# A change to a kernel

A Trainium2 kernel in raw Bass. Each change is traced through the code before it is run; then its result is given, and at the end why.

## The inputs

The reference program's inputs, by name, type and shape:

~~~text
x: float32 [3125, 128]
src: int32 [50000]
dst: int32 [50000]
edge_attr_4: float32 [50000, 4]
L0_gnn_enc_W: float32 [4, 128]
L0_gnn_enc_b: float32 [128]
L0_gnn_eW1: float32 [384, 256]
L0_gnn_eb1: float32 [256]
L0_gnn_eW2: float32 [256, 128]
L0_gnn_eb2: float32 [128]
L0_gnn_eg: float32 [128]
L0_gnn_ebeta: float32 [128]
L0_gnn_nW1: float32 [256, 256]
L0_gnn_nb1: float32 [256]
L0_gnn_nW2: float32 [256, 128]
L0_gnn_nb2: float32 [128]
L0_gnn_ng: float32 [128]
L0_gnn_nbeta: float32 [128]
~~~

## The kernel

This version passes the check below. Parts that the changes do not touch are left out, as marked.

~~~python
from contextlib import ExitStack
import concourse.bass as bass
from concourse import mybir
F32, F16, F8, I32 = mybir.dt.float32, mybir.dt.float16, mybir.dt.float8e4, mybir.dt.int32
ALU = mybir.AluOpType
ACT = mybir.ActivationFunctionType
AX = mybir.AxisListType
ds = bass.ds
P = 128
N, E = 3125, 50000
D, H, RAW, STEPS, EPS = 128, 256, 4, 4, 1e-5
TPG = 4
GE = TPG * P
G1 = -(-E // GE)
NT = -(-N // P)
NPAD = NT * P
# ... lines 17 to 19 left out
CH = 5
NCH = NT // CH
CW = CH * P
EP, EC = 125, 400
R = 4
R8 = 8
RE = 8
HOLD = 2
BIAS_ACT = True
R12 = 12
LAG = 4
EARLY = 4
SHIFTS = (16, 24, 32, 40, 48)
HALF_N = P // 2
# ... lines 34 to 44 stand in the diff
        def sb(name, shape, dt):
            return ctx.enter_context(nc.sbuf_tensor(name, shape, dt))
        def sem(name):
            return ctx.enter_context(nc.semaphore(name))
        def dram(name, shape, dt):
            return nc.dram_tensor(name, shape, dt, kind="Internal").ap()
        node_tables = dram("node_tables", [2, NPAD, 2 * H], F16)
        p_table, q_table = node_tables[0, :, :], node_tables[1, :, :]
        matrices = dram("matrices", [G2, P, GE // 2], F32)
        state = dram("state", [G2, P, TPG * 2 * D], F16)
# ... lines 55 to 62 stand in the diff
        idx_all = sb("idx_all", [P, G2, TPG], I32)
        rel_all = sb("rel_all", [P, TPG, P], F32)
# ... lines 65 to 69 left out
        part_cmp = sb("part_cmp", [P, 1], F32)
# ... lines 71 to 82 left out
        w_pq = sb("w_pq", [P, 2, H], F32)
# ... lines 84 to 87 left out
        p_bias = sb("p_bias", [P, H], F16)
# ... lines 89 to 91 left out
        beta_sum = sb("beta_sum", [P, 1], F32)
        ones16 = sb("ones16", [P, P], F16)
        ident16 = sb("ident16", [P, P], F16)
        ident32 = sb("ident32", [P, P], F32)
        node_iota = sb("node_iota", [P, P], F16)
# ... lines 97 to 102 stand in the diff
            a = cut[0]
            cut[0] += words
            assert cut[0] <= ARENA, cut[0]
            v = arena[:, a:a + words]
            return v if dt == F32 else v.bitcast(dt)
# ... lines 108 to 112 left out
        gu = [take(GE) for _ in range(R)]
        e_new = [take(GE) for _ in range(R)]
        rows_at = cut[0]
# ... lines 116 to 126 stand in the diff
        xf = [take(CW).rearrange("p (t f) -> p t f", t=CH) for _ in range(2)]
        stn = [take(8) for _ in range(2)]
# ... lines 129 to 136 left out
        cut[0] = 0
        pq = [take(2 * H, F16).rearrange("p (k s e) -> p k s e", s=2, k=2) for _ in range(CH)]
        cut[0] = rows_at
# ... lines 140 to 142 left out
        cut[0] = q_at
        un = take(CW).rearrange("p (t f) -> p t f", t=CH)
        cut[0] = 0
# ... lines 146 to 155 left out
        cut[0] = SCRATCH
# ... lines 157 to 159 left out
        s_int = take(GE, I32)
        rel16 = take(GE // 2, F16)
# ... lines 162 to 168 stand in the diff
        def gtake(words, dt=F32):
            a = gcut[0]
# ... lines 171 to 195 left out
        psum = ctx.enter_context(nc.psum_tensor("psum", [P, 8, 512], F32))
        def ps_h(k):
            return psum[:, 2 * k:2 * k + 2, :]
        def ps_v(k):
            return psum[:, 4 + k, :]
        ps_t = psum[:, 6, :].bitcast(F16)
        ps_e = psum[:, 6, :]
        ps_a = psum[:, 7, :]
        def nothing(*unused):
            pass
        class Sems:
            def __init__(self, prefix):
# ... lines 208 to 212 left out
        SU = Sems("setup")
        GS = Sems("general")
        Z = Sems("init")
        ES = Sems("edge")
        ND = Sems("node")
        fenced = sem("fenced")
        phase = sem("phase")
# ... lines 220 to 222 left out
        def fence(eng):
            eng.sem_inc(fenced, 1)
# ... lines 225 to 239 left out
        def setup_sp(sp):
            def load(dst, src, name="w"):
                sp.dma_start(dst, src).then_inc(SU(name), 16)
# ... lines 243 to 255 left out
            load(ng_row[:, :], ng.partition_broadcast(P), "w")
            load(nbeta_row[:, :], nbeta.partition_broadcast(P), "w")
# ... lines 258 to 263 stand in the diff
            sp.wait_ge(SU("zeroed"), 1)
# ... lines 265 to 271 stand in the diff
            load(x0_all[0:N - whole * P, whole, :], x_in[whole * P:N, :], "x")
            sp.wait_ge(SU("flag"), 1)
# ... lines 274 to 284 stand in the diff
            sp.wait_ge(SU("cols"), 4)
# ... lines 286 to 292 stand in the diff
            sp.dma_start(g_attr[0:EP, :, :], attr_in.rearrange("(p e) w -> p e w", p=EP).bitcast(I32)).then_inc(GS("in"), 16)
# ... lines 294 to 299 left out
            sp.sem_inc(GS("ready"), 1)
            sp.wait_ge(GS("sorted"), 1)
            sp.dma_start(g_all, records.rearrange("(g e) w -> g e w", e=GE)).then_inc(GS("back"), 16)
            sp.wait_ge(GS("attr"), 1)
            sp.dma_start(attr_p.rearrange("(g e) w -> g e w", e=GE).bitcast(I32), g_attr2).then_inc(GS("attr_out"), 16)
            sp.wait_ge(GS("attr_out"), 16)
        def setup_pool(pool):
# ... lines 307 to 309 left out
            pool.memset(ones16[:, :], 1.0).then_inc(SU("const"), 1)
            pool.memset(ident32[:, :], 0.0).then_inc(SU("ident"), 1)
# ... lines 312 to 324 left out
        def general_pool(pool):
# ... lines 326 to 331 left out
            def column_pair(j):
                for k in range(2):
                    if later(j):
                        pool.wait_ge(GS(f"put{k}"), 16 * j)
                    pool.tensor_copy(g_stage[k], g_rec[:, ds(2 * j + k, 1), :].rearrange("p a w -> p (a w)")).then_inc(GS("staged"), 1)
                    pool.tensor_copy(g_spos[k], g_pos[:, ds(2 * j + k, 1)]).then_inc(GS("staged"), 1)
# ... lines 338 to 346 left out
            pool.sem_inc(GS("sorted"), 1)
        def setup_dve(dve):
            chain = SU("dve")
            n = [0]
            def done(i):
                i.then_inc(chain, 1)
# ... lines 353 to 363 stand in the diff
            done(dve.memset(wide_col[:, :], 0.0))
# ... lines 365 to 386 left out
            dve.sem_inc(SU("width"), 1)
# ... lines 388 to 423 left out
            dve.tensor_copy(rel_all[:, :, 0:G2], psum[:, 2, :].rearrange("p (t g) -> p t g", t=TPG)[:, :, 0:G2]).then_inc(SU("cols"), 1)
# ... lines 425 to 428 left out
            dve.tensor_copy(win[0:1, 0:G2], psum[0:1, 0, 128:128 + G2]).then_inc(SU("cols"), 1)
            dve.tensor_scalar(half_win[0:1, :, 0:G2], psum[0:1, 0, 2 * P:4 * P].rearrange("a (h g) -> a h g", h=2)[:, :, 0:G2], 2.0, None, ALU.mult).then_inc(SU("cols"), 1)
# ... lines 431 to 437 left out
            enc = enc_bd[:, :, :].rearrange("a t f -> a (t f)")
# ... lines 439 to 474 left out
            def done(i):
                i.then_inc(c, 1)
                n[0] += 1
                dve.wait_ge(c, n[0])
# ... lines 479 to 512 left out
            dve.tensor_copy(g_attr2, g_all[:, :, 2:2 + RAW]).then_inc(GS("attr"), 1)
# ... lines 514 to 543 left out
        class Groups:
            U = R
            def __init__(self, S, lo, hi):
                self.S, self.lo, self.hi = S, lo, hi
            def loop(self, eng, body, back, ahead):
                U = self.U
# ... lines 550 to 571 left out
            def ring(self, g):
                return 16 * (g // R + 1)
# ... lines 574 to 585 left out
                def store_matrices(g):
                    if g not in here:
                        return
                    sp.wait_ge(S("oht"), count(g))
                    sp.wait_ge(S("oh"), count(g))
                    sp.dma_start(matrices[g, :, :], both0[g % R]).then_inc(S(f"oh{g % R}"), 16)
# ... lines 592 to 619 left out
                def turn(g):
                    if g not in here:
                        return
                    pe.wait_ge(S(f"at{g % R}"), ring(g))
                    if g - 2 in here:
                        pe.wait_ge(S("atlo"), count(g - 2))
                    pe.transpose(psum[0:TPG * RAW + 1, g % 2, 0:P], at_in[g % R], ident32[:, :]).then_inc(S("atT"), 1)
                def encode(g):
                    if g not in here:
                        return
                    pe.wait_ge(S("atlo"), count(g))
                    if g - 2 in here:
                        pe.wait_ge(S("enc"), count(g - 2))
                    pe.matmul(psum[:, 2 + g % 2, :], at16[g % 2][0:96, :], enc16[:, :],
                              start=True, stop=True).then_inc(S("encm"), 1)
# ... lines 635 to 672 left out
                def turned(g):
                    if g not in here:
                        return
                    act.wait_ge(S("atT"), count(g))
                    if g - 2 in here:
                        act.wait_ge(S("encm"), count(g - 2))
                    for row in (0, 32):
                        x = act.copy(at16[g % 2][row:row + TPG * RAW + 1, :], psum[0:TPG * RAW + 1, g % 2, 0:P])
                    x.then_inc(S("atc"), 1)
                def silu(g):
                    if g not in here:
                        return
                    act.wait_ge(S("encm"), count(g))
                    if g - R in here:
                        act.wait_ge(S("lo"), count(g - R))
                    act.activation(e0[g % R], psum[:, 2 + g % 2, :], ACT.Silu).then_inc(S("enc"), 1)
                def high(g):
                    if g not in here:
                        return
                    k = g % R
                    act.wait_ge(S("enc"), count(g))
                    if g - R in here:
                        act.wait_ge(S(f"st{k}"), ring(g - R))
                    act.copy(st0[k][:, 0, :], e0[k]).then_inc(S("hi"), 1)
# ... lines 697 to 718 left out
            def pool(self, pool):
                S, here, count = self.S, self.here, self.count
                for g in here:
                    k = g % R
                    pool.wait_ge(S("hi"), count(g))
                    pool.tensor_tensor(st0[k][:, 1, :], e0[k], st0[k][:, 0, :], ALU.subtract).then_inc(S("lo"), 1)
# ... lines 725 to 737 left out
                    dve.tensor_scalar(oht0[k], rel_b[k], part_cmp[:, :], None, ALU.is_equal, saturate=False).then_inc(S("oht"), 1)
# ... lines 739 to 773 left out
        I1, I2 = Init(Z, 0, G1, True), Init(Z, G1, G2, False)
        class Edge(Groups):
# ... lines 776 to 781 left out
            def ring(self, s, i, off, r=R):
                return s * len(range(off % r, self.per_step, r)) + i * (self.U // r) + off // r + 1
# ... lines 784 to 849 left out
            def pe_parts(self, pe, s):
                S, U = self.S, self.U
# ... lines 852 to 932 left out
            def act_parts(self, act, s):
                S, U = self.S, self.U
                c = lambda i, off: s * self.per_step + U * i + off + 1
                def silu(i, off):
                    if not self.has(i, off):
                        return
                    k2 = off % 2
                    act.wait_ge(S("h"), c(i, off))
                    if self.has(i, off - 2):
                        act.wait_ge(S("v"), c(i, off - 2))
                    act.activation(hh[k2], ps_h(k2), ACT.Silu).then_inc(S("hh"), 1)
                    act.activation(ps_h(k2), ps_h(k2), ACT.Silu).then_inc(S("h32"), 1)
# ... lines 945 to 958 left out
                def turned(i, off):
                    if not self.has(i, off):
                        return
                    k2 = off % 2
                    act.wait_ge(S("transposed"), c(i, off))
                    if self.has(i, off - 2):
                        act.wait_ge(S("h"), c(i, off - 2))
                    act.copy(eT[k2], ps_t[:, :].rearrange("c (k e) -> c k e", k=2)).then_inc(S("eT"), 1)
# ... lines 967 to 989 left out
            def dve_slots(self, dve, s):
                S, U = self.S, self.U
                c = lambda i, off: s * self.per_step + U * i + off + 1
                def low(i, off):
                    if not self.has(i, off):
                        return
                    k2 = off % 2
                    dve.wait_ge(S("hh"), c(i, off))
                    dve.wait_ge(S("h32"), c(i, off))
                    if self.has(i, off - 2):
                        dve.wait_ge(S("v"), c(i, off - 2))
                    dve.scalar_tensor_tensor(hl[k2], ps_h(k2), 1.0, hh[k2], ALU.mult, ALU.subtract).then_inc(S("hl"), 1)
# ... lines 1002 to 1056 left out
                    dve.tensor_tensor(agg[:, ds(w, P)], agg[:, ds(w, P)], ps_a[:, 0:P], ALU.add).then_inc(S("added"), 1)
# ... lines 1058 to 1083 left out
            def dve(self, dve, s):
                slot = self.dve_slots(dve, s)
                def body(i):
                    for j in range(self.U):
                        slot(i, j)
                self.loop(dve, body, back=LAG + 3, ahead=0)
        class Fast:
            def __init__(self, S):
                self.S = S
            def ring(self, n, r=R):
                return n // r + 1
            def gathered(self, n):
# ... lines 1096 to 1118 stand in the diff
                                     q_table.rearrange("n (s e) -> (n s) e", s=2)[ds(w, P), :]).then_inc(S(f"q{k}"), 16)
                def store(n):
                    sp.wait_ge(S("el"), n + 1)
# ... lines 1122 to 1135 stand in the diff
                        load_matrices(n)
                node(sp, s)
            def pool(self, pool, s):
                S = self.S
# ... lines 1140 to 1145 stand in the diff
                    for t in range(TPG):
                        if t == HOLD and n > R:
# ... lines 1148 to 1152 left out
            def pe(self, pe, s, node):
                S = self.S
                first, last = s * G1, (s + 1) * G1 - 1
# ... lines 1156 to 1162 stand in the diff
                    fence(pe)
                    for half in range(2):
# ... lines 1165 to 1170 left out
                    for t in range(TPG):
                        for half in range(2):
                            for p in range(2):
                                x = pe.matmul(ps_h(k2)[:, half, t * P:(t + 1) * P],
# ... lines 1175 to 1181 stand in the diff
                            x = pe.matmul(ps_h(k2)[:, half, :], w[:, cols], turned_in[n % RE][:, p, :],
                                          start=False, stop=w is w1_lo, skip_group_check=True)
                    x.then_inc(S("h"), 1)
                def output(n):
                    k2 = n % 2
                    if BIAS_ACT and n - first >= 2:
                        pe.wait_ge(S("seed"), n - 2 * s - 1)
# ... lines 1189 to 1194 stand in the diff
                        for half in range(2):
# ... lines 1196 to 1199 left out
                def turn_back(n):
# ... lines 1201 to 1208 left out
                    x.then_inc(S("turned"), 1)
                def node_sums(n):
                    if n < first:
                        return
# ... lines 1213 to 1229 stand in the diff
                    node_sums(n - LAG - 3)
                output(last)
                turn_back(last - 3)
                node_sums(last - 6)
# ... lines 1234 to 1239 left out
                pe.wait_ge(S("gu"), last + 1)
# ... lines 1241 to 1250 left out
                pe.wait_ge(S("added"), last + 1)
# ... lines 1252 to 1259 left out
            def act(self, act, s, node):
                S = self.S
                first, last = s * G1, (s + 1) * G1 - 1
                def silu(n):
                    k2 = n % 2
                    act.wait_ge(S("h"), n + 1)
                    if n >= 2:
                        act.wait_ge(S("v"), n - 1)
                    act.activation(hh[k2], ps_h(k2), ACT.Silu).then_inc(S("hh"), 1)
                    act.activation(ps_h(k2), ps_h(k2), ACT.Silu).then_inc(S("h32"), 1)
                def seed(n):
# ... lines 1271 to 1276 stand in the diff
                    k2, pair = n % 2, n // 2 % 2
# ... lines 1278 to 1287 left out
                def high(n):
# ... lines 1289 to 1292 left out
                    if n >= R:
                        act.wait_ge(S("sum"), n - R + 1)
                        if n - R < (STEPS - 1) * G1:
# ... lines 1296 to 1307 stand in the diff
                high(last - 3)
                node_hidden(1)
# ... lines 1310 to 1327 left out
            def dve(self, dve, s, node):
                S = self.S
                first, last = s * G1, (s + 1) * G1 - 1
                def here(n):
                    return first <= n <= last
                def low(n):
# ... lines 1334 to 1360 left out
                def scale(n, t):
# ... lines 1362 to 1364 left out
                    if t == 0:
                        dve.wait_ge(S("newton"), self.newton_base(n) + NEWTON_OPS)
                        dve.wait_ge(S("gu"), n + 1)
                        dve.wait_ge(S("turned"), n + 1)
# ... lines 1369 to 1374 left out
                def low_new(n):
# ... lines 1376 to 1379 left out
                    dve.scalar_tensor_tensor(st_out[k][:, 1, :], e_new[k], 1.0, st_out[k][:, 0, :],
                                             ALU.mult, ALU.subtract).then_inc(S("el"), 1)
# ... lines 1382 to 1384 left out
                def add_window(n, w):
                    if not here(n):
                        return
# ... lines 1388 to 1396 stand in the diff
                        add_window(n - LAG - 3, w)
# ... lines 1398 to 1405 left out
                    else:
# ... lines 1407 to 1410 left out
                        for t in range(TPG):
                            scale(n - LAG, t)
                        gains(n - 1)
# ... lines 1414 to 1419 stand in the diff
                        shift(SHIFTS.index(g))
                    if g - 4 in SHIFTS and node.final:
                        add_root(SHIFTS.index(g - 4))
                update(0, nothing)
                for g in range(G1 + 4, G1 + 6):
                    slot(first + g)
# ... lines 1426 to 1431 stand in the diff
                    last_norm(1)
                    update(3, nothing)
# ... lines 1434 to 1448 left out
        S1, S2 = Edge(ES, 0, G1, G2), Edge(ES, G1, G2, G2)
        F1 = Fast(ES)
        HALF = CW // 2
# ... lines 1452 to 1458 left out
        class Node:
# ... lines 1460 to 1470 left out
            def pe(self, pe, s):
                self.schedule(*self.pe_parts(pe, s))
            def act(self, act, s):
                hidden, output, tables, normalise = self.act_parts(act, s)
                self.schedule(hidden, output, lambda c: (tables(c), normalise(c)))
# ... lines 1476 to 1499 left out
            def pe_parts(self, pe, s):
                S = self.S
                def hidden(c):
# ... lines 1503 to 1505 left out
                    for j, (half, m) in enumerate(QUARTERS):
                        if 4 * c + j >= 2:
                            pe.wait_ge(S("act1"), 4 * a + j - 1)
                        cols = slice(c * CW + half * HALF, c * CW + (half + 1) * HALF)
# ... lines 1510 to 1512 left out
                def output(c, after):
# ... lines 1514 to 1518 left out
                    for t in range(CH):
                        pe.wait_ge(S("act1"), 4 * a + (2 if t < 2 else 4))
                        pe.matmul(ps_u(t), ones16[:, :], u_bias[:, :], start=True, stop=False, skip_group_check=True)
                        for k in range(2):
                            x = pe.matmul(ps_u(t), hN[c % 2][:, k, t * P:(t + 1) * P], nw2[:, k, :], start=False, stop=k == 1,
                                          skip_group_check=True)
# ... lines 1525 to 1552 left out
            def act_parts(self, act, s):
# ... lines 1554 to 1577 left out
                def tables(c):
# ... lines 1579 to 1581 left out
                    for part, tiles in enumerate((CH - 1, 1)):
                        act.wait_ge(S("xTp"), 2 * b + part + 1)
                        first = c * CW + part * (CH - 1) * P
# ... lines 1585 to 1601 left out
            def dve_parts(self, dve, s):
# ... lines 1603 to 1630 left out
                def last_norm(c):
# ... lines 1632 to 1634 left out
                    def done(n, x):
                        x.then_inc(S("final"), 1)
                        dve.wait_ge(S("final"), steps + n)
# ... lines 1638 to 1649 left out
                    dve.scalar_tensor_tensor(nmf[c % 2], bag[:, :, 0:1].rearrange("p t s -> p (t s)"), -1.0, nvf[c % 2],
                                             ALU.mult, ALU.mult).then_inc(S("centre"), 1)
                def low(c, t):
                    if not self.tables or c < 0:
                        return
                    _, b = self.counts(s, c)
                    dve.wait_ge(S("phi"), CH * b + t + 1)
                    dve.tensor_tensor(pq[t][:, :, 1, :], ps_p(t).rearrange("p (k h) -> p k h", k=2),
                                      pq[t][:, :, 0, :], ALU.subtract).then_inc(S("plo"), 1)
                return update, low, last_norm, shift, add_root
            def dve(self, dve, s):
                update, low, last_norm, shift, add_root = self.dve_parts(dve, s)
# ... lines 1662 to 1670 left out
        node_mid = Node(ND, True, True, False)
        node_end = Node(ND, True, False, True)
        def general_or_not(eng, then, otherwise=lambda: None):
            with eng.If(eng.value_load(flag[0:1, 0:1], min_val=0, max_val=1) > 0):
                then()
# ... lines 1676 to 1682 stand in the diff
            dve.wait_ge(k, s * 5 + 2)
            n = [s * 5 + 2]
            def done(i):
                i.then_inc(k, 1)
# ... lines 1687 to 1695 stand in the diff
                begin(eng, s)
                edges(eng, s)
                end_phase()
                eng.wait_ge(phase, 3 + 3 * s + 1)
# ... lines 1700 to 1702 left out
                eng.wait_ge(phase, 3 + 3 * s + 2)
# ... lines 1704 to 1709 stand in the diff
            if looped:
# ... lines 1711 to 1719 left out
        def _(sp):
# ... lines 1721 to 1774 stand in the diff
def kernel(**inputs):
# ... lines 1776 to 1780 left out
    arrays, args = {}, []
    for name in _INS:
        a = _np.ascontiguousarray(inputs[name])
# ... lines 1784 to 1789 stand in the diff
~~~

## The check

Each version is built for the chip and then run in the instruction-level simulator with its race detector on. The run must end, and the outputs must be finite and agree with the reference within bounds. A version can fail by a data race, a semaphore race, a deadlock, NaN or inf, wrong values, a read of memory that it has not written, or a refusal by the build. The simulator fills memory that was never written with NaN and refuses most reads of bytes that still belong to an earlier tile.

## Change 1, to the kernel above

~~~diff
--- before.py
+++ after.py
@@ -34,11 +34,11 @@
 HALF_E = GE // 2
 SORT = 15616
 SCRATCH = SORT + GE * 12
-ARENA = SCRATCH + 4400
+ARENA = SCRATCH + 5440
 RSQRT_SEED = float(0x5F3759DF)
 NEWTON = 3
 NEWTON_OPS = 2 + 3 * NEWTON
-def build_program(nc, x_in, src_in, dst_in, attr_in, enc_W, enc_b, eW1, eb1, eW2, eb2, eg, ebeta,
+def build_program(nc, attr_t, x_in, src_in, dst_in, attr_in, enc_W, enc_b, eW1, eb1, eW2, eb2, eg, ebeta,
                   nW1, nb1, nW2, nb2, ng, nbeta, out):
     ctx = ExitStack()
     with ctx:
@@ -55,8 +55,8 @@
         rel_rows = dram("rel_rows", [G2, GE], F16)
         attr_p = dram("attr_p", [G2 * GE, RAW], F32)
         records = dram("records", [G2 * GE, 8], I32)
-        agg = sb("agg", [P, NPAD], F32)
-        degree = sb("degree", [P, NPAD], F32)
+        agg_deg = sb("agg_deg", [P, 2, NPAD], F32)
+        agg, degree = agg_deg[:, 0, :], agg_deg[:, 1, :]
         x0_all = sb("x0_all", [P, NT, D], F32)
         x_all = sb("x_all", [P, NT, D], F32)
         xT_all = sb("xT_all", [P, NPAD], F32)
@@ -97,6 +97,7 @@
         part_iota = sb("part_iota", [P, 1], F32)
         enc_bd = sb("enc_bd", [TPG * RAW + 1, TPG, D], F32)
         enc16 = sb("enc16", [3 * 32, TPG * D], F16)
+        enc5 = sb("enc5", [RAW + 1, D], F32)
         arena = sb("arena", [P, ARENA], F32)
         cut = [0]
         def take(words, dt=F32):
@@ -116,11 +117,16 @@
         rows = [take(TPG * H, F16).rearrange("p (t c) -> p t c", t=TPG) for _ in range(R)]
         q_at = cut[0]
         q_win = [take(H, F16) for _ in range(R)]
+        eT_at = cut[0]
         eT = [take(GE, F16).rearrange("p (k e) -> p k e", k=2) for _ in range(2)]
+        cut[0] = eT_at
         turned_in = st_in
         both = [take(GE // 2) for _ in range(R12)]
         oh = [x[:, 0:GE // 4].bitcast(F8) for x in both]
         oht = [x[:, GE // 4:GE // 2].bitcast(F8) for x in both]
+        at5 = [take(GE) for _ in range(R)]
+        rel_w = [take(GE // 2, F16) for _ in range(R)]
+        e0f = [take(GE) for _ in range(2)]
         nv = [take(2 * TPG) for _ in range(2)]
         rs = [take(2 * TPG) for _ in range(2)]
         nt = [take(2 * TPG) for _ in range(2)]
@@ -162,7 +168,6 @@
         tmpw = take(GE)
         tmpv = take(GE)
         red = take(16)
-        zero = take(GE)
         cut[0] = 0
         gp = arena[:, 0:SORT]
         gcut = [0]
@@ -258,6 +263,8 @@
             for k in range(2):
                 load(nb1_col[:, k:k + 1], nb1[k * P:(k + 1) * P].rearrange("(p a) -> p a", a=1), "w")
             load(beta_col[:, :], ebeta.rearrange("(p a) -> p a", a=1), "w")
+            load(enc5[0:RAW, :], enc_W, "w")
+            load(enc5[RAW:RAW + 1, :], enc_b.rearrange("(a f) -> a f", a=1), "w")
             load(p_bias32[:, :], eb1.rearrange("(a f) -> a f", a=1), "w")
             load(tmpv[0:1, 2 * D:3 * D], eb2.rearrange("(a f) -> a f", a=1), "w")
             load(tmpv[0:1, 3 * D:4 * D], nb2.rearrange("(a f) -> a f", a=1), "w")
@@ -265,7 +272,7 @@
             for t in range(TPG):
                 load(enc_bd[t * RAW:(t + 1) * RAW, t, :], enc_W, "w")
                 load(enc_bd[TPG * RAW:TPG * RAW + 1, t, :], enc_b.rearrange("(a f) -> a f", a=1), "w")
-            sp.wait_ge(SU("xzero"), 2)
+            sp.wait_ge(SU("xzero"), 1)
             whole = N // P
             for t in range(0, whole, 4):
                 load(x0_all[:, t:t + 4, :], x_in[t * P:(t + 4) * P, :].rearrange("(t p) f -> p t f", p=P), "x")
@@ -274,11 +281,7 @@
             with sp.If(sp.value_load(flag[0:1, 0:1], min_val=0, max_val=1) > 0):
                 general_sp(sp)
             with sp.Else():
-                sp.dma_start(attr_p[0:E, :].rearrange("e w -> (e w)").rearrange("(a b) -> a b", a=100),
-                             attr_in.rearrange("e w -> (e w)").rearrange("(a b) -> a b", a=100)).then_inc(SU("attr"), 16)
-                sp.dma_start(attr_p[E:G1 * GE, :].rearrange("e w -> (e w)").rearrange("(a b) -> a b", a=16),
-                             zero[0:16, 0:(G1 * GE - E) * RAW // 16]).then_inc(SU("attr"), 16)
-                sp.wait_ge(SU("attr"), 32)
+                sp.nop()
             sp.wait_ge(SU("rel"), 1)
             sp.dma_start(rel_rows[:, :], rel16[0:G2, :]).then_inc(SU("relrow"), 16)
             sp.wait_ge(SU("relrow"), 16)
@@ -286,7 +289,7 @@
             sp.wait_ge(SU("weights"), 1)
             sp.wait_ge(SU("xcopy"), 1)
             sp.sem_inc(phase, 1)
-        NW = 16 * (16 + 2 * TPG)
+        NW = 16 * (18 + 2 * TPG)
         def general_sp(sp):
             sp.dma_start(g_dst[0:EP, :], dst_in.rearrange("(p e) -> p e", p=EP)).then_inc(GS("in"), 16)
             sp.dma_start(g_src[0:EP, :], src_in.rearrange("(p e) -> p e", p=EP)).then_inc(GS("in"), 16)
@@ -353,11 +356,10 @@
                 n[0] += 1
                 dve.wait_ge(chain, n[0])
             done(dve.memset(red, 0.0))
-            dve.memset(zero, 0.0).then_inc(SU("xzero"), 1)
             done(dve.memset(p_bias[:, :], 0.0))
             done(dve.memset(v_bias[:, :], 0.0))
             done(dve.memset(u_bias[:, :], 0.0))
-            done(dve.memset(degree[:, :], 0.0))
+            done(dve.memset(agg_deg[:, :, :], 0.0))
             dve.memset(x0_all[:, N // P, :], 0.0).then_inc(SU("xzero"), 1)
             done(dve.memset(rel_all[:, :, :], 0.0))
             done(dve.memset(beta_sum[:, :], 0.0))
@@ -1096,23 +1098,157 @@
                 return self.S(f"rows{n % R}"), 16 * TPG * self.ring(n)
             def newton_base(self, n):
                 return n // 2 * NEWTON_OPS
+            def before(self, k, r):
+                return len(range(k, G1, r))
+            def input_loads(self, sp):
+                def load(n):
+                    k = n % R
+                    if n >= R:
+                        sp.wait_ge(Z("oht"), n - R + 1)
+                        sp.wait_ge(Z("encm"), n - R + 1)
+                    count = min(GE, E - n * GE)
+                    sp.dma_start(at5[k][0:RAW, 0:count], attr_t[:, n * GE:n * GE + count]).then_inc(Z(f"at{k}"), 16)
+                    sp.dma_start(rel_w[k], rel_rows[n:n + 1, :].rearrange("a e -> (a e)").partition_broadcast(P)).then_inc(Z(f"rb{k}"), 16)
+                return load
+            def begin_sp(self, sp):
+                load = self.input_loads(sp)
+                sp.wait_ge(Z("one"), R)
+                for n in range(R):
+                    load(n)
+                for t in range(NT):
+                    sp.wait_ge(Z("tab_lo"), t + 1)
+                    sp.dma_start(node_tables[:, t * P:(t + 1) * P, :].rearrange("k n e -> n k e"),
+                                 pq[t % R].rearrange("p k s e -> p k (s e)")).then_inc(Z(f"tab{t % R}"), 16)
+                for k in range(R):
+                    sp.wait_ge(Z(f"tab{k}"), 16 * len(range(k, NT, R)))
+            def encoded(self, n):
+                return ps_v(n % 2) if n >= 2 else psum[:, 7, :]
+            def encodes(self, pe):
+                def encode(n):
+                    if n >= G1:
+                        return
+                    pe.wait_ge(Z(f"at{n % R}"), 16 * self.ring(n))
+                    if n == 1:
+                        pe.wait_ge(Z("enc"), n)
+                    if n >= 4:
+                        pe.wait_ge(self.S("gu"), n - 3)
+                    pe.matmul(self.encoded(n), enc5[:, :], at5[n % R][0:RAW + 1, :],
+                              start=True, stop=True, skip_group_check=True).then_inc(Z("encm"), 1)
+                return encode
+            def begin_pe(self, pe):
+                quads = -(-NT // TPG)
+                def turn(q):
+                    if q >= quads:
+                        return
+                    if q >= 3:
+                        pe.wait_ge(Z("tab_xT"), q - 2)
+                    for t in range(q * TPG, min((q + 1) * TPG, NT)):
+                        x = pe.transpose(psum[:, 4 + q % 3, (t % TPG) * P:(t % TPG + 1) * P], x_all[:, t, :], ident32[:, :])
+                    x.then_inc(Z("tab_turn"), 1)
+                def project(t):
+                    pe.wait_ge(Z("tab_xT"), t // TPG + 1)
+                    if t >= R:
+                        pe.wait_ge(Z("tab_lo"), t - R + 1)
+                    pe.matmul(psum[:, t % R, :], xT_all[:, t * P:(t + 1) * P], w_pq[:, :, :].rearrange("p k h -> p (k h)"),
+                              start=True, stop=False, skip_group_check=True)
+                    pe.matmul(psum[:, t % R, 0:H], ones16[:, :], p_bias[:, :], start=False, stop=True,
+                              skip_group_check=True).then_inc(Z("tab_pq"), 1)
+                encode = self.encodes(pe)
+                turn(0)
+                turn(1)
+                for t in range(NT):
+                    project(t)
+                    if t % TPG == 0:
+                        turn(t // TPG + 2)
+                    if t in (2, 8):
+                        encode((2, 8).index(t))
+            def encode_acts(self, act):
+                def silu(n):
+                    if n >= G1:
+                        return
+                    act.wait_ge(Z("encm"), n + 1)
+                    if n >= 2:
+                        act.wait_ge(Z("lo"), n - 1)
+                    act.activation(e0f[n % 2], self.encoded(n), ACT.Silu).then_inc(Z("enc"), 1)
+                def high(n):
+                    if n >= G1:
+                        return
+                    act.wait_ge(Z("enc"), n + 1)
+                    if n >= RE:
+                        act.wait_ge(self.S("turned"), n - RE + 1)
+                    act.copy(turned_in[n % RE][:, 0, :], e0f[n % 2]).then_inc(Z("hi"), 1)
+                return silu, high
+            def begin_act(self, act):
+                def turned(q):
+                    first, last = q * TPG, min((q + 1) * TPG, NT)
+                    if first >= NT:
+                        return
+                    act.wait_ge(Z("tab_turn"), q + 1)
+                    act.copy(xT_all[:, first * P:last * P], psum[:, 4 + q % 3, 0:(last - first) * P]).then_inc(Z("tab_xT"), 1)
+                silu, high = self.encode_acts(act)
+                turned(0)
+                turned(1)
+                for t in range(NT):
+                    act.wait_ge(Z("tab_pq"), t + 1)
+                    if t >= R:
+                        act.wait_ge(Z(f"tab{t % R}"), 16 * (t // R))
+                    act.copy(pq[t % R][:, :, 0, :], psum[:, t % R, :].rearrange("p (k h) -> p k h", k=2)).then_inc(Z("tab_hi"), 1)
+                    if t % TPG == 0:
+                        turned(t // TPG + 2)
+                    if t in (4, 10):
+                        silu((4, 10).index(t))
+                    if t in (12, 13):
+                        high(t - 12)
+            def first_matrices(self, dve):
+                def matrices_of(n):
+                    if n >= G1:
+                        return
+                    k = n % R
+                    if n >= R12:
+                        dve.wait_ge(self.S("sum"), n - R12 + 1)
+                        dve.wait_ge(self.S(f"oh{k}"), 16 * self.ring(n - R12))
+                    dve.wait_ge(Z(f"rb{k}"), 16 * self.ring(n))
+                    dve.tensor_scalar(oht[n % R12], rel_w[k], part_cmp[:, :], None, ALU.is_equal, saturate=False).then_inc(Z("oht"), 1)
+                    dve.tensor_tensor(oh[n % R12].rearrange("p (t n) -> p t n", t=TPG),
+                                      node_iota[:, :].unsqueeze(1).to_broadcast([P, TPG, P]),
+                                      rel_all[:, :, n:n + 1].to_broadcast([P, TPG, P]), ALU.is_equal, saturate=False).then_inc(Z("oh"), 1)
+                def low(n):
+                    if n >= G1:
+                        return
+                    dve.wait_ge(Z("hi"), n + 1)
+                    dve.scalar_tensor_tensor(turned_in[n % RE][:, 1, :], e0f[n % 2], 1.0, turned_in[n % RE][:, 0, :],
+                                             ALU.mult, ALU.subtract).then_inc(Z("lo"), 1)
+                return matrices_of, low
+            def begin_dve(self, dve):
+                matrices_of, low = self.first_matrices(dve)
+                for k in range(R):
+                    dve.memset(at5[k][0:RAW + 1, :], 1.0).then_inc(Z("one"), 1)
+                matrices_of(0)
+                matrices_of(1)
+                for t in range(NT):
+                    dve.wait_ge(Z("tab_hi"), t + 1)
+                    dve.tensor_tensor(pq[t % R][:, :, 1, :], psum[:, t % R, :].rearrange("p (k h) -> p k h", k=2),
+                                      pq[t % R][:, :, 0, :], ALU.subtract).then_inc(Z("tab_lo"), 1)
+                low(0)
             def sp(self, sp, s, node):
                 S = self.S
+                load_inputs = self.input_loads(sp)
+                def store_matrices(n):
+                    sp.wait_ge(Z("oh"), n + 1)
+                    sp.dma_start(matrices[n, :, :], both[n % R12]).then_inc(S(f"oh{n % R}"), 16)
                 def load_state(n):
-                    if n >= RE:
-                        sp.wait_ge(S("turned"), n - RE + 1)
-                    if n >= G1:
-                        sp.wait_ge(S(f"out{(n - G1) % R}"), 16 * self.ring(n - G1))
+                    sp.wait_ge(S("turned"), n - RE + 1)
+                    sp.wait_ge(S(f"out{(n - G1) % R}"), 16 * self.ring(n - G1))
                     sp.dma_start(turned_in[n % RE].rearrange("f k (t e) -> f (k t) e", t=TPG),
                                  state[n % G1, :, :], transpose=True).then_inc(S(f"st{n % RE}"), 16)
                 def load_matrices(n):
-                    if n >= R:
-                        sp.wait_ge(S("h"), n - R + 1)
-                    if n >= R12:
-                        sp.wait_ge(S("sum"), n - R12 + 1)
+                    sp.wait_ge(S("h"), n - R + 1)
+                    sp.wait_ge(S("sum"), n - R12 + 1)
                     sp.dma_start(both[n % R12], matrices[n % G1, :, :]).then_inc(S(f"oh{n % R}"), 16)
                 def load_rows(n):
                     k = n % R
+                    if s == 0 and n >= R:
+                        sp.wait_ge(S("h"), n - R + 1)
                     for h in range(2):
                         w = sp.value_load(half_win[0:1, h, n % G1:n % G1 + 1], min_val=0, max_val=2 * (N - HALF_N))
                         sp.dma_start(q_win[k][:, h * H:(h + 1) * H],
@@ -1122,14 +1258,21 @@
                     sp.dma_start(state[n % G1, :, :], st_out[n % R].rearrange("p k e -> p (k e)")).then_inc(S(f"out{n % R}"), 16)
                 first = s * G1
                 for n in range(first, first + G1 + LAG + 6):
-                    if n < first + G1:
-                        if s == 0 or n >= first + 3:
+                    if first + 3 <= n < first + G1:
+                        if s:
                             load_state(n)
                             load_matrices(n)
+                        elif n + 1 < G1:
+                            load_inputs(n + 1)
+                    if s == 0 and 3 <= n < G1 + 3:
+                        store_matrices(n - 3)
                     if first <= n - LAG - 6 < first + G1 and s < STEPS - 1:
                         store(n - LAG - 6)
                     if n < first + G1:
                         load_rows(n)
+                if s == 0:
+                    for k in range(R):
+                        sp.wait_ge(S(f"oh{k}"), 16 * self.before(k, R))
                 if s < STEPS - 1:
                     for n in range(first + G1, first + G1 + 3):
                         load_state(n)
@@ -1140,6 +1283,9 @@
                 if s:
                     for t in range(CH):
                         pool.wait_ge(ND(f"tab{t}"), 16 * NCH * s)
+                else:
+                    for k in range(R):
+                        pool.wait_ge(Z(f"tab{k}"), 16 * len(range(k, NT, R)))
                 for n in range(s * G1, (s + 1) * G1):
                     if n >= R:
                         pool.wait_ge(S("src"), n - R + 1)
@@ -1156,7 +1302,10 @@
                 def hidden(n):
                     k, k2 = n % R, n % 2
                     both_hot = oht[n % R12]
-                    pe.wait_ge(S(f"oh{k}"), 16 * self.ring(n))
+                    if s:
+                        pe.wait_ge(S(f"oh{k}"), 16 * self.ring(n))
+                    else:
+                        pe.wait_ge(Z("oht"), n + 1)
                     pe.wait_ge(S(f"q{k}"), 32 * self.ring(n))
                     if n >= 2:
                         pe.wait_ge(S("hl"), n - 1)
@@ -1175,7 +1324,10 @@
                                               rows[k][:, t, p * H + half * D:p * H + half * D + D], ident16[:, :],
                                               start=False, stop=False, skip_group_check=True)
                     x.then_inc(S("src"), 1)
-                    pe.wait_ge(S(f"st{n % RE}"), 16 * self.ring(n, RE))
+                    if s:
+                        pe.wait_ge(S(f"st{n % RE}"), 16 * (self.ring(n, RE) - self.before(n % RE, RE)))
+                    else:
+                        pe.wait_ge(Z("lo"), n + 1)
                     for half in range(2):
                         cols = slice(half * D, (half + 1) * D)
                         for w, p in ((w1_hi, 0), (w1_hi, 1), (w1_lo, 0)):
@@ -1189,6 +1341,8 @@
                     else:
                         if n >= 2:
                             pe.wait_ge(S("gu"), n - 1)
+                        if s == 0:
+                            pe.wait_ge(Z("enc"), n + 3)
                         pe.matmul(ps_v(k2), ones16[:, :], v_bias[:, :], start=True, stop=False, skip_group_check=True)
                     pe.wait_ge(S("hl"), n + 1)
                     for t in range(TPG):
@@ -1213,17 +1367,30 @@
                     pe.wait_ge(S("el"), n + 1)
                     if n:
                         pe.wait_ge(S("added"), n)
+                    if s == 0:
+                        pe.wait_ge(Z("oh"), n + 1)
                     fence(pe)
+                    for t in range(TPG if s == 0 else 0):
+                        pe.matmul(ps_a[:, P:2 * P], ones16[:, :], oh[n % R12][:, t * P:(t + 1) * P],
+                                  start=t == 0, stop=t == TPG - 1, skip_group_check=True)
                     for t in range(TPG):
                         for p in range(2):
                             x = pe.matmul(ps_a[:, 0:P], st_out[n % R][:, p, t * P:(t + 1) * P], oh[n % R12][:, t * P:(t + 1) * P],
                                           start=t == 0 and p == 0, stop=t == TPG - 1 and p == 1, skip_group_check=True)
                     x.then_inc(S("sum"), 1)
-                node_hidden, node_output, node_tables_of = node.pe_parts(pe, s)
+                chunk_hidden, node_output, node_tables_of = node.pe_parts(pe, s)
+                def node_hidden(c):
+                    if s == 0:
+                        pe.wait_ge(SU("seeded"), c + 1)
+                    chunk_hidden(c)
+                encode = self.encodes(pe) if s == 0 else nothing
                 if s:
                     pe.wait_ge(ND("plo"), NT * s)
+                else:
+                    pe.wait_ge(Z("tab_lo"), NT)
                 for n in range(first, last + 1):
                     hidden(n)
+                    encode(n + 2)
                     if n > first:
                         output(n - 1)
                     turn_back(n - LAG)
@@ -1271,6 +1438,8 @@
                     if not BIAS_ACT or n - first < 2:
                         return
                     act.wait_ge(S("gu"), n - 1)
+                    if s == 0:
+                        act.wait_ge(Z("enc"), min(n + 3, G1))
                     act.copy(ps_v(n % 2).rearrange("p (t f) -> p t f", t=TPG),
                              v_row[:, :].unsqueeze(1).to_broadcast([P, TPG, D])).then_inc(S("seed"), 1)
                 def squares(n):
@@ -1296,12 +1465,15 @@
                             act.wait_ge(S(f"out{k}"), 16 * self.ring(n - R))
                     act.copy(st_out[k][:, 0, :], e_new[k]).then_inc(S("eh"), 1)
                 node_hidden, node_output, node_tables_of, normalise = node.act_parts(act, s)
+                encode_silu, encode_high = self.encode_acts(act) if s == 0 else (nothing, nothing)
                 for n in range(first, last + 1):
                     silu(n)
+                    encode_silu(n + 2)
                     seed(n)
                     if n > first:
                         squares(n - 1)
                     high(n - LAG - 1)
+                    encode_high(n + 2)
                 squares(last)
                 high(last - 4)
                 node_hidden(0)
@@ -1388,9 +1560,23 @@
                     if n:
                         dve.wait_ge(S("added"), n)
                     dve.wait_ge(S("sum"), n + 1)
-                    dve.tensor_tensor(agg[:, ds(w, P)], agg[:, ds(w, P)], ps_a[:, 0:P], ALU.add).then_inc(S("added"), 1)
+                    if s == 0:
+                        dve.tensor_tensor(agg_deg[:, :, ds(w, P)], agg_deg[:, :, ds(w, P)],
+                                          ps_a[:, 0:2 * P].rearrange("p (k f) -> p k f", k=2), ALU.add).then_inc(S("added"), 1)
+                    else:
+                        dve.tensor_tensor(agg[:, ds(w, P)], agg[:, ds(w, P)], ps_a[:, 0:P], ALU.add).then_inc(S("added"), 1)
+                def seed_chunk(c):
+                    if s:
+                        return
+                    dve.wait_ge(S("added"), last + 1 if c == NCH - 1 else last - LAG - 3)
+                    cols = slice(c * CW, (c + 1) * CW)
+                    dve.scalar_tensor_tensor(agg[:, cols], degree[:, cols], beta_sum[:, :], agg[:, cols],
+                                             ALU.mult, ALU.add).then_inc(SU("seeded"), 1)
+                matrices_of, first_low = self.first_matrices(dve) if s == 0 else (nothing, nothing)
                 def slot(n):
                     w = window(n - LAG - 3)
+                    matrices_of(n + 2)
+                    first_low(n + 1)
                     low(n)
                     if n % 2:
                         root(n - 3, 0, 1)
@@ -1414,6 +1600,8 @@
                 update, low_table, last_norm, shift, add_root = node.dve_parts(dve, s)
                 for g in range(G1 + 4):
                     slot(first + g)
+                    if G1 - 1 <= g < G1 + 3:
+                        seed_chunk(g - G1 + 1)
                     if g in SHIFTS:
                         if s:
                             dve.wait_ge(node.S("xTp"), 2 * node.counts(s - 1, SHIFTS.index(g))[1] + 2)
@@ -1426,6 +1614,7 @@
                 update(1, nothing)
                 for g in range(G1 + 6, G1 + 7):
                     slot(first + g)
+                seed_chunk(NCH - 1)
                 if node.final:
                     last_norm(0)
                     update(2, nothing)
@@ -1676,7 +1865,7 @@
             with eng.Else():
                 eng.nop()
                 otherwise()
-        def step_bias(dve, s):
+        def step_bias(dve, s, seed=True, seeds=1):
             k = SU("bias")
             dve.tensor_tensor(beta_sum[:, :], beta_sum[:, :], beta_col[:, :], ALU.add).then_inc(k, 1)
             dve.tensor_tensor(p_bias32[:, :], p_bias32[:, :], beta_w1[:, :], ALU.add).then_inc(k, 1)
@@ -1687,9 +1876,10 @@
                 n[0] = n[0] + 1
                 dve.wait_ge(k, n[0])
             pair_p_bias(done, dve)
-            dve.tensor_scalar(agg[:, :], degree[:, :], beta_sum[:, :], None, ALU.mult).then_inc(SU("seeded"), 1)
-            dve.wait_ge(SU("seeded"), s + 1)
-        def general_steps(eng, init_extra, begin, edges, edges_extra, node, last_node, end_phase, looped):
+            if seed:
+                dve.tensor_scalar(agg[:, :], degree[:, :], beta_sum[:, :], None, ALU.mult).then_inc(SU("seeded"), 1)
+                dve.wait_ge(SU("seeded"), s + seeds)
+        def general_steps(eng, first_init, init_extra, begin, edges, edges_extra, node, last_node, end_phase, looped):
             def step(s, node):
                 eng.wait_ge(phase, 3 + 3 * s)
                 fence(eng)
@@ -1704,6 +1894,8 @@
                 fence(eng)
                 node(eng, s)
                 end_phase()
+            first_init(eng)
+            end_phase()
             eng.wait_ge(phase, 2)
             init_extra(eng)
             end_phase()
@@ -1721,54 +1913,48 @@
             def end_phase():
                 sp.sem_inc(phase, 1)
             def fast():
+                F1.begin_sp(sp)
                 for s in range(STEPS):
                     F1.sp(sp, s, node_of(s).sp)
             setup_sp(sp)
             sp.wait_ge(phase, 1)
-            I1.sp(sp)
-            sp.sem_inc(phase, 1)
-            general_or_not(sp, lambda: general_steps(sp, I2.sp, nothing, S1.sp, S2.sp, node_mid.sp, node_end.sp, end_phase, False), fast)
+            general_or_not(sp, lambda: general_steps(sp, I1.sp, I2.sp, nothing, S1.sp, S2.sp, node_mid.sp, node_end.sp, end_phase, False), fast)
         @block.gpsimd
         def _(pool):
             def fast():
-                pool.wait_ge(phase, 2)
                 for s in range(STEPS):
                     F1.pool(pool, s)
             setup_pool(pool)
             pool.wait_ge(phase, 1)
-            I1.pool(pool)
-            general_or_not(pool, lambda: general_steps(pool, I2.pool, nothing, S1.pool, S2.pool, nothing, nothing, nothing, False), fast)
+            general_or_not(pool, lambda: general_steps(pool, I1.pool, I2.pool, nothing, S1.pool, S2.pool, nothing, nothing, nothing, False), fast)
         @block.vector
         def _(dve):
             def fast():
-                dve.wait_ge(phase, 2)
+                F1.begin_dve(dve)
                 for s in range(STEPS):
-                    step_bias(dve, s)
+                    step_bias(dve, s, seed=s > 0, seeds=NCH)
                     F1.dve(dve, s, node_of(s))
             setup_dve(dve)
             dve.wait_ge(phase, 1)
-            I1.dve(dve)
-            general_or_not(dve, lambda: general_steps(dve, I2.dve, step_bias, S1.dve, S2.dve, node_mid.dve, node_end.dve, nothing, True), fast)
+            general_or_not(dve, lambda: general_steps(dve, I1.dve, I2.dve, step_bias, S1.dve, S2.dve, node_mid.dve, node_end.dve, nothing, True), fast)
         @block.scalar
         def _(act):
             def fast():
-                act.wait_ge(phase, 2)
+                F1.begin_act(act)
                 for s in range(STEPS):
                     F1.act(act, s, node_of(s))
             setup_act(act)
             act.wait_ge(phase, 1)
-            I1.act(act)
-            general_or_not(act, lambda: general_steps(act, I2.act, nothing, S1.act, S2.act, node_mid.act, node_end.act, nothing, True), fast)
+            general_or_not(act, lambda: general_steps(act, I1.act, I2.act, nothing, S1.act, S2.act, node_mid.act, node_end.act, nothing, True), fast)
         @block.tensor
         def _(pe):
             def fast():
-                pe.wait_ge(phase, 2)
+                F1.begin_pe(pe)
                 for s in range(STEPS):
                     F1.pe(pe, s, node_of(s))
             setup_pe(pe)
             pe.wait_ge(phase, 1)
-            I1.pe(pe)
-            general_or_not(pe, lambda: general_steps(pe, I2.pe, nothing, S1.pe, S2.pe, node_mid.pe, node_end.pe, nothing, True), fast)
+            general_or_not(pe, lambda: general_steps(pe, I1.pe, I2.pe, nothing, S1.pe, S2.pe, node_mid.pe, node_end.pe, nothing, True), fast)
 _INS = ['x', 'src', 'dst', 'edge_attr_4', 'L0_gnn_enc_W', 'L0_gnn_enc_b', 'L0_gnn_eW1', 'L0_gnn_eb1',
         'L0_gnn_eW2', 'L0_gnn_eb2', 'L0_gnn_eg', 'L0_gnn_ebeta', 'L0_gnn_nW1', 'L0_gnn_nb1', 'L0_gnn_nW2',
         'L0_gnn_nb2', 'L0_gnn_ng', 'L0_gnn_nbeta']
@@ -1784,6 +1970,9 @@
         arrays[f"in_{name}"] = a
         args.append(nc.dram_tensor(f"in_{name}", a.shape, _mybir.dt.from_np(a.dtype), kind="ExternalInput").ap())
     args.append(nc.dram_tensor("out_0", (N, D), _mybir.dt.float32, kind="ExternalOutput").ap())
+    attr_t = _np.ascontiguousarray(_np.asarray(inputs["edge_attr_4"]).T)
+    arrays["in_edge_attr_t"] = attr_t
+    args.insert(0, nc.dram_tensor("in_edge_attr_t", attr_t.shape, _mybir.dt.from_np(attr_t.dtype), kind="ExternalInput").ap())
     build_program(nc, *args)
     r = _run(nc, [arrays], core_ids=[0])
     return r.results[0]["out_0"]
~~~

### Trace

1. Hunks in order.
 - ARENA grows by 1040 words. An `attr_t` argument is added.
 - `agg` and `degree` become halves of `agg_deg`. `enc5` is new.
 - `eT` now shares arena words with the first `both` slots. `at5`, `rel_w` and `e0f` are new; `zero` goes.
 - Setup: two weight loads, `NW` from 16 to 18, `xzero` wait from 2 to 1, the fast branch's `attr_p` writes dropped.
 - Fast gains `begin_*`: tables in PSUM banks 0-3, turns in banks 4-6, encodes in bank 7 and `ps_v`.
 - Step 0 builds `oht`/`oh` on DVE, stores them to `matrices` under `oh{n % R}`, and computes degree in `ps_a[:, P:2 * P]`.
 - `seed_chunk` replaces the step-0 seed. The general path takes I1 inside its branch. The host adds the transposed attributes.

2. Setup counts. The two `enc5` loads add 32, and `NW` adds 32. With the `zero` memset gone, one printed `xzero` increment remains, against a wait for 1. The `agg_deg` memset zeroes both halves, so `agg` has a base for step 0. Closed.

3. Space. `at5` 4·512, `rel_w` 4·256 and `e0f` 2·512 add 4096 words; sharing `eT` returns 1024. The full arena sum includes unprinted takes, and `assert cut[0] <= ARENA` guards it. SBUF grows by 4160 + 512 bytes per partition; the total cannot be formed. Whether Edge uses `both` beside `eT` is left out.

4. Table stage. `quads` is 7. `project(24)` waits `tab_xT` for 7; ACT's `turned(6)` runs after t=16 and PE's `turn(6)` also after t=16, so the wait is met. Bank `t % R` is rewritten only after `tab_lo` t-3. DVE reads it after `tab_hi`, so ACT and DVE never meet in a bank. For `pq[t % R]`, ACT waits `tab{t % R}` at 16·(t//4), so one store per semaphore is in flight. `p_bias` changes in `step_bias` only after DVE has seen `tab_hi` 25, hence after every projection. Closed.

5. Encode banks. `encode(0)` and `encode(1)` use bank 7; the second waits `enc` 1. `encode(2)` uses bank 4 after all turns were copied (`tab_xT` 7 was waited on PE). `output(0)` waits `enc` 3 before overwriting bank 4. `encode(4)` waits `gu` 1, and ACT's `seed(2)` waits `enc` 5 before writing that bank. At the tail `min(n + 3, G1)` caps at 98. Closed by those waits.

6. Could the new encode chain deadlock? PE `hidden(n)` needs `lo` n+1, which DVE gives in `slot(n-1)`; that needs `hi` n+1, from ACT's iteration n-2. ACT's `encode_silu(n + 2)` needs `encm` n+3, issued just after `hidden(n)`, and `lo` n+1. Every edge points to an earlier item. For n=8, `high` waits `turned` 1 from PE iteration 4; ACT reaches `encode_high(8)` at iteration 6. Closed.

7. Inputs. Four `one` increments precede the first loads, and row 4 stays 1.0. The last load has count 50000 - 97·512 = 336; the remaining columns of slot 1 hold group 93's finite data. Their one-hots depend on `rel_all`, whose padding values are not shown. `load(n)` waits `oht` n-3 and `encm` n-3, whose producers had waited `rb` and `at`, so each of those semaphores has one load in flight. The fp32 matmul has K=5, M=128, N=512: one bank, legal.

8. Degree. The group in `ps_a[:, P:2 * P]` finishes before the second group's `start` clears the bank's bits. The Trainium skill's PSUM page says such a clear leaves data alone, so the degree sums survive. DVE takes one PSUM input, 256 columns. `seed_chunk(0)` follows slot 97, which has added windows up to 90; its wait for 90 is met. Chunk 0..3 correctness needs later windows to lie above node 2560; the flag's computation, which chooses the fast path, is left out. `seeded` reaches 5 in step 0, and step 1 waits 1 + 5 = 6. Closed.

9. Step change. `st` for n=98, slot 2: 16·(13 - 12) = 16, the first load. `oh2` for n=98: ring 25, with 24 stores before it. SP waits for all stores before the step-1 loads. Counts agree.

10. Matrix stores inside step 0. SP does
 `sp.wait_ge(Z("oh"), n + 1)` then `sp.dma_start(matrices[n, :, :], both[n % R12]).then_inc(S(f"oh{n % R}"), 16)`.
 DVE, before reusing a slot, does
 `dve.wait_ge(self.S(f"oh{k}"), 16 * self.ring(n - R12))`.
 The slot ring is 12 but there are four semaphores. For `matrices_of(12)`: k=0, the wait is `oh0` >= 16 and means store 0. Stores 4 and 8 also increment `oh0`. Is store 4 held until store 0 has finished?

11. Test of that order. Store 4 is issued in SP iteration 7 after `oh` 5. `matrices_of(4)` has no `oh{k}` wait, since 4 < 12. Between stores 0 and 4, SP waits on `Z("oht")`, `Z("encm")`, `Z("oh")` and `h`, none of which depends on the store's completion. No printed wait on `oh0` precedes store 4: `hidden` in step 0 now waits `Z("oht")`, no longer `oh{k}`. Store 8 comes in iteration 11, while DVE reaches `matrices_of(12)` in slot 10. So store 4 can be in flight with store 0.

12. Consequence. The DMA page of the Trainium skill says completion is not FIFO per issuing engine, and that two DMAs in flight on one semaphore let a wait pass on the later one's partial increments. While both are in flight, `oh0` >= 16 can be met by, say, 12 from store 0 and 4 from store 4. With that wait alone DVE could then overwrite `both[0]` while store 0 still reads it. In a middle trip, `matrices_of(52)`: the wait is 16·11 for store 40, with store 48 possibly outstanding. At 97: `oh1`, 16·22 for store 85, with store 93. The other wait there, `sum` n-11, covers PE's reads.

13. Contrast with the replaced form. `load_matrices(n)` waited `h` n-3, and that `hidden` had waited `oh{k}` for n-4, so one transfer per semaphore was outstanding. The removed `hidden` wait took that ordering with it in step 0. `load_rows` received an `h` wait in its place; the stores did not.

14. Weighing. Banks, encode handshakes, seeding and step counts close. The suspected fault is the `oh{n % R}` wait with later stores on the same semaphore already issued, first met at n=12. A data race on `both` would be the same fault seen from memory. The forecast is a semaphore race; the doubt is whether the detector treats stores from one queue as ordered.

Verdict before the run: it fails with a semaphore race (chance of passing: 35 in 100).

### Result

The version passed the check.

## Why change 1 passed

A near version failed with a data race:

~~~text
PsumBankConflict: PSUM bank conflict (core 0): Activation READ(psum) and the earlier PE WRITE(psum) both use PSUM bank 7, partitions 0-31, and nothing orders them: the earlier instruction is PE instruction #530 and engine Activation is only synchronized with PE instructions through #510.
Prior Instruction I-94395 :  PE Matmult out=[dt.float32@psum_set+3584:[[4096, 128], [1, 128]]] in=[dt.float8e4@arena_set+74112:[[108800, 128], [1, 128]], dt.float16@arena_set+15232:[[54400, 128], [1, 128]]] start_tensor_calc=False stop_tensor_calc=True tile_size=(128, 128) tile_position=(0, 0)  update:S[edge_sum]++1
[cut]
~~~

From that version to this one (the hunks that bear on the fault; 5 others are left out):

~~~diff
--- before.py
+++ after.py
@@ -207,5 +207,4 @@
         ps_e = psum[:, 6, :]
         ps_a = psum[:, 7, :]
-        ps_x = psum[:, 7, 2 * P:4 * P]
         def nothing(*unused):
             pass
@@ -1123,13 +1122,16 @@
                 for k in range(R):
                     sp.wait_ge(Z(f"tab{k}"), 16 * len(range(k, NT, R)))
-            def encode_halves(self, pe):
-                def encode(n, h):
+            def encoded(self, n):
+                return ps_v(n % 2) if n >= 2 else psum[:, 7, :]
+            def encodes(self, pe):
+                def encode(n):
                     if n >= G1:
                         return
-                    if h == 0:
-                        pe.wait_ge(Z(f"at{n % R}"), 16 * self.ring(n))
-                    if n or h:
-                        pe.wait_ge(Z("enc"), 2 * n + h)
-                    pe.matmul(ps_x, enc5[:, :], at5[n % R][0:RAW + 1, h * HALF_E:(h + 1) * HALF_E],
+                    pe.wait_ge(Z(f"at{n % R}"), 16 * self.ring(n))
+                    if n == 1:
+                        pe.wait_ge(Z("enc"), n)
+                    if n >= 4:
+                        pe.wait_ge(self.S("gu"), n - 3)
+                    pe.matmul(self.encoded(n), enc5[:, :], at5[n % R][0:RAW + 1, :],
                               start=True, stop=True, skip_group_check=True).then_inc(Z("encm"), 1)
                 return encode
@@ -1159,19 +1161,18 @@
                     if t % TPG == 0:
                         turn(t // TPG + 2)
-                    if t in (2, 8, 12, 16):
-                        j = (2, 8, 12, 16).index(t)
-                        encode(j // 2, j % 2)
+                    if t in (2, 8):
+                        encode((2, 8).index(t))
             def encode_acts(self, act):
-                def silu(n, h):
+                def silu(n):
                     if n >= G1:
                         return
-                    act.wait_ge(Z("encm"), 2 * n + h + 1)
-                    if n >= 2 and h == 0:
+                    act.wait_ge(Z("encm"), n + 1)
+                    if n >= 2:
                         act.wait_ge(Z("lo"), n - 1)
-                    act.activation(e0f[n % 2][:, h * HALF_E:(h + 1) * HALF_E], ps_x, ACT.Silu).then_inc(Z("enc"), 1)
+                    act.activation(e0f[n % 2], self.encoded(n), ACT.Silu).then_inc(Z("enc"), 1)
                 def high(n):
                     if n >= G1:
                         return
-                    act.wait_ge(Z("enc"), 2 * n + 2)
+                    act.wait_ge(Z("enc"), n + 1)
                     if n >= RE:
                         act.wait_ge(self.S("turned"), n - RE + 1)
@@ -1342,4 +1342,6 @@
                         if n >= 2:
                             pe.wait_ge(S("gu"), n - 1)
+                        if s == 0:
+                            pe.wait_ge(Z("enc"), n + 3)
                         pe.matmul(ps_v(k2), ones16[:, :], v_bias[:, :], start=True, stop=False, skip_group_check=True)
                     pe.wait_ge(S("hl"), n + 1)
@@ -1389,8 +1391,7 @@
                 for n in range(first, last + 1):
                     hidden(n)
-                    encode(n + 2, 0)
+                    encode(n + 2)
                     if n > first:
                         output(n - 1)
-                    encode(n + 2, 1)
                     turn_back(n - LAG)
                     node_sums(n - LAG - 3)
@@ -1438,4 +1439,6 @@
                         return
                     act.wait_ge(S("gu"), n - 1)
+                    if s == 0:
+                        act.wait_ge(Z("enc"), min(n + 3, G1))
                     act.copy(ps_v(n % 2).rearrange("p (t f) -> p t f", t=TPG),
                              v_row[:, :].unsqueeze(1).to_broadcast([P, TPG, D])).then_inc(S("seed"), 1)
~~~

The likeliest place to break was PSUM bank 7, which `ps_a` and the encoder share. In the near version `ps_x = psum[:, 7, 2 * P:4 * P]` took every encoder half. The message names a PE matmul at `psum_set+3584`; 3584 / 512 = 7, and its `edge_sum` update marks it as the last matmul of `node_sums`. The Activation read is likely the silu of `ps_x`. There PE issued `encode(n + 2, 1)` and then `node_sums(n - LAG - 3)`, with no wait for that silu between them. Disjoint columns do not help: the PSUM skill page makes bank × quadrant the unit of collision.

The passing line is `return ps_v(n % 2) if n >= 2 else psum[:, 7, :]`. Only encodes 0 and 1 touch bank 7, and `output(0)` waits `Z("enc")` for 3 long before `node_sums(0)`, in PE iteration 7.

From n=2 the encodes use banks 4 and 5. From n=4 `encode(n)` waits `gu` n-3, the previous output in that bank. `output` (n + 3, for outputs 0 and 1) and `seed` (`min(n + 3, G1)`, from n=2) wait for `enc` before overwriting it.

The trace in hindsight. The forecast was wrong. Steps 11 to 14 went wrong: they carried the overlap of stores 0 and 4 on `oh0` straight to DVE's wait and into the checker's verdict. The count holds: `matrices_of(12)` waits `oh0` for 16; but before it DVE's `low(9)` waited `hh` 10, so PE's `hidden(9)` had waited `q1` for `load_rows(9)`, which SP issued after stores 0 and 4. The run did not report that wait, likely because this chain already covers stores 0 and 4.

Step 5 closed the encode banks correctly but never set the `psum[:, 7, :]` reads against the `node_sums` writes to `ps_a`, and step 8 looked at that bank's accumulate bits and DVE's read of it, not at the encoder. `output(0)`'s `pe.wait_ge(Z("enc"), n + 3)` would have closed that pair. The recounted figures (4096 words, ring 25, 22, 336) stand.

To carry over. When a change places a new producer in a PSUM bank that another stage already uses, check every engine pair on that bank, disjoint columns included, and find the wait between them. Report a completion-order hazard from a skill page apart from a forecast of the checker.
